# A change to a kernel

A Trainium2 kernel in Tile for eight cores. Each change is traced through the code before it is run; then its result is given, and at the end why.

## The inputs

From the reference program:

~~~python
kernel_name = 'mk_adaln_ffn_d1_seqx_r8_3888e0'
~~~

The reference program's inputs, by name, type and shape, before any split over the cores:

~~~text
x: bfloat16 [8, 128, 256]
cond_2048: bfloat16 [8, 256]
L0_cond_Wq: bfloat16 [128, 128]
L0_cond_Wk: bfloat16 [128, 128]
L0_cond_Wv: bfloat16 [128, 128]
L0_cond_b: bfloat16 [1]
L0_ffn_w_gate: bfloat16 [1024, 256]
L0_ffn_w_up: bfloat16 [1024, 256]
L0_ffn_w_down: bfloat16 [256, 1024]
L0_ffn_ln_weight: bfloat16 [1024]
~~~

## The kernel

This version passes the check below.

~~~python
import math
import concourse.bass as bass
import concourse.tile as tile
from concourse import mybir
from concourse.libnrt import CoreAddress, get_dma_mask_from_physical, logical_to_physical_core_id
BF = mybir.dt.bfloat16
F16 = mybir.dt.float16
F32 = mybir.dt.float32
ALU = mybir.AluOpType
ACT = mybir.ActivationFunctionType
AX = mybir.AxisListType
MAGIC = 1536.0
ALLC = ("core_a", "core_b", "hbm")
GROUPS = [list(range(8))]
SC = 1.0 / math.sqrt(8.0)
def input_shard_spec():
    return {
        "x": (ALLC, None, None),
        "cond_2048": (ALLC, None),
        "L0_ffn_w_gate": (ALLC, None),
        "L0_ffn_w_up": (ALLC, None),
        "L0_ffn_w_down": (None, ALLC),
    }
def kernel(tc: tile.TileContext, ins: dict, outs: list) -> None:
    nc = tc.nc
    out = outs[0]
    ET = mybir.EngineType
    with (
        tc.sbuf_pool(name="sb", bufs=1) as sb,
        tc.sbuf_pool(name="pp", bufs=5) as pp,
        tc.psum_pool(name="ps_t", bufs=1) as ps_t,
        tc.manual_schedule(),
    ):
        def t(shape, dt, name):
            return sb.tile(shape, dt, name=name)
        wk, wq, wv = (t([128, 128], BF, n) for n in ("wk", "wq", "wv"))
        xs = t([128, 256], BF, "xs")
        wg, wu = t([128, 256], BF, "wg"), t([128, 256], BF, "wu")
        wd = t([128, 2, 128], BF, "wd")
        mk = t([128, 2], BF, "mk")
        mrow = t([128, 256], BF, "mrow")
        lnw = t([128, 1024], BF, "lnw")
        every = t([128, 8, 3], F32, "every")
        qg, qu, qd = (t([128, 8, 256], BF, n) for n in ("qg", "qu", "qd"))
        parts_in = [(r0, r1, t([128, r1 - r0, 256], BF, "in%d" % r0)) for r0, r1 in ((1, 2), (2, 6), (6, 8))]
        nc.sync.dma_start(out=wq[:], in_=ins["L0_cond_Wq"][:, :])
        nc.sync.dma_start(out=wk[:], in_=ins["L0_cond_Wk"][:, :])
        nc.sync.dma_start(out=xs[:], in_=ins["x"][0, :, :])
        nc.sync.dma_start(out=wv[:], in_=ins["L0_cond_Wv"][:, :])
        nc.sync.dma_start(out=mk[:], in_=ins["cond_2048"][0, :].rearrange("(t p) -> p t", p=128))
        nc.sync.dma_start(out=wg[:], in_=ins["L0_ffn_w_gate"][:, :])
        nc.sync.dma_start(out=wu[:], in_=ins["L0_ffn_w_up"][:, :])
        nc.sync.dma_start(out=wd[:], in_=ins["L0_ffn_w_down"][:, :].rearrange("(t p) i -> p t i", p=128))
        nc.sync.dma_start(out=lnw[:], in_=ins["L0_ffn_ln_weight"][:].unsqueeze(0).broadcast_to([128, 1024]))
        nc.sync.dma_start(out=mrow[:], in_=ins["cond_2048"][0, :].unsqueeze(0).broadcast_to([128, 256]))
        onesb = t([128, 512], BF, "onesb")
        ones = t([128, 128], F32, "ones")
        dmy = t([128, 1], F32, "dmy")
        nc.vector.memset(onesb[:], 1.0)
        nc.vector.memset(ones[:], 1.0)
        nc.scalar.activation(dmy[:], ones[:, 0:1], ACT.Exp)
        ident, identh = t([128, 128], BF, "ident"), t([128, 128], F16, "identh")
        nc.gpsimd.affine_select(out=ident[:], in_=onesb[:, 0:128], pattern=[[-1, 128]], compare_op=ALU.is_equal,
                                fill=0.0, base=0, channel_multiplier=1)
        bm, bm0 = t([128, 8], F32, "bm"), t([128, 16], F32, "bm0")
        bm1, bo = t([128, 16], F32, "bm1"), t([128, 16], BF, "bo")
        nc.gpsimd.affine_select(out=bm0[:], in_=ones[:, 0:16], pattern=[[-8, 16]], compare_op=ALU.is_ge,
                                fill=0.0, base=0, channel_multiplier=1)
        nc.gpsimd.affine_select(out=bm1[:], in_=bm0[:], pattern=[[8, 16]], compare_op=ALU.is_ge,
                                fill=0.0, base=7, channel_multiplier=-1)
        nc.vector.tensor_tensor(bm[:], bm1[:, 0:8], bm1[:, 8:16], ALU.add)
        for _, _, d in parts_in:
            nc.vector.memset(d[:].bitcast(F32), 0.0)
        ph_m = t([128, 1], F32, "ph_m")
        nc.gpsimd.memset(ph_m[:], -0.5)
        nc.gpsimd.tensor_copy(bo[:], bm1[:])
        nc.gpsimd.tensor_copy(identh[:], ident[:])
        pw_ = ps_t.tile([128, 512], F32, name="warm", tag="d")
        def warm(n, cols=128):
            for _ in range(n):
                nc.tensor.matmul(pw_[:, 0:cols], lhsT=onesb[:, 0:128], rhs=onesb[:, 0:cols], start=True, stop=True)
        yn = t([128, 2, 128], BF, "yn")
        mean = t([128, 3], F32, "mean")
        with tc.collective(replica_groups=GROUPS, shared_outs=[every[:], qg[:], qu[:], qd[:]] + [d[:] for _, _, d in parts_in], sems=7) as cc:
            with tc.psum_pool(name="ps_s", bufs=2) as ps_s:
                warm(13)
                wkT, wqT, wvT = (t([128, 128], BF, n) for n in ("wkT", "wqT", "wvT"))
                pTq = ps_t.tile([128, 128], BF, name="pTq", tag="c")
                nc.tensor.transpose(pTq[:], wq[:], ident[:])
                nc.vector.tensor_copy(wqT[:], pTq[:])
                warm(2)
                pTk = ps_s.tile([128, 128], BF, name="pTk", tag="ps")
                nc.tensor.transpose(pTk[:], wk[:], ident[:])
                nc.vector.tensor_copy(wkT[:], pTk[:])
                warm(3)
                pK = [ps_t.tile([128, 128], F32, name="pK0", tag="b"), ps_s.tile([128, 128], F32, name="pK1", tag="ps")]
                pQ = ps_t.tile([128, 256], F32, name="pQ", tag="a")
                nc.tensor.matmul(pQ[:], lhsT=wqT[:], rhs=xs[:], start=True, stop=True)
                nc.tensor.matmul(pK[0][:], lhsT=wkT[:], rhs=xs[:, 0:128], start=True, stop=True)
                nc.tensor.matmul(pK[1][:], lhsT=wkT[:], rhs=xs[:, 128:256], start=True, stop=True)
                kT, qT = t([128, 256], BF, "kT"), t([128, 256], BF, "qT")
                km = t([128, 8, 256], BF, "km")
                nc.scalar.activation(qT[:], pQ[:], ACT.Copy)
                for k in range(2):
                    nc.vector.tensor_scalar(km[:, 0, k * 128 : (k + 1) * 128], pK[k][:], bm[:, 0:1], None, ALU.mult)
                pTv = ps_t.tile([128, 128], BF, name="pTv", tag="c")
                nc.tensor.transpose(pTv[:], wv[:], ident[:])
                warm(4)
                for k in range(2):
                    nc.vector.tensor_copy(kT[:, k * 128 : (k + 1) * 128], pK[k][:])
                nc.vector.tensor_copy(wvT[:], pTv[:])
                pe_tiles, ps_tiles = {}, {}
                def mask_k(eng, u):
                    eng.tensor_scalar(km[:, u, :], kT[:], bm[:, u : u + 1], 1.0, ALU.mult, ALU.mult)
                def s_mm(u):
                    ps = ps_s.tile([128, 2, 2, 256], F32, name="ps", tag="ps")
                    ps_tiles[u] = ps
                    for k in range(2):
                        for r in range(2):
                            nc.tensor.matmul(ps[:, r, k, :], lhsT=km[64 * r : 64 * r + 64, u, k * 128 : (k + 1) * 128],
                                             rhs=qT[64 * r : 64 * r + 64, :], start=True, stop=True, tile_position=(64 * r, 0))
                def s_exp(u):
                    pe = pp.tile([128, 2, 2, 256], BF, name="pe")
                    pe_tiles[u] = pe
                    nc.scalar.activation(pe[:], ps_tiles[u][:], ACT.Exp, scale=SC)
                va = t([128, 2, 16, 9], BF, "va")
                def s_pv(u, py):
                    for r in range(2):
                        for qt in range(2):
                            for k in range(2):
                                nc.tensor.matmul(py[:, qt, r, u if u < 6 else u - 6, :],
                                                 lhsT=pe_tiles[u][:, r, k, qt * 128 : (qt + 1) * 128],
                                                 rhs=va[:, k, 8 * r + u, :], start=(k == 0), stop=(k == 1))
                s_mm(0)
                s_exp(0)
                mask_k(nc.vector, 1)
                warm(3)
                mkf = t([128, 2], F32, "mkf")
                nc.gpsimd.tensor_copy(mkf[:], mk[:])
                for k in range(2):
                    nc.gpsimd.tensor_copy(va[:, k, :, 8:9], mk[:, k : k + 1].unsqueeze(2).broadcast_to([128, 16, 1]))
                mask_k(nc.gpsimd, 4)
                mask_k(nc.gpsimd, 5)
                pv = ps_t.tile([128, 2, 128], F32, name="pv", tag="b")
                for k in range(2):
                    nc.tensor.matmul(pv[:, k, :], lhsT=xs[:, k * 128 : (k + 1) * 128], rhs=wvT[:], start=True, stop=True)
                s_mm(1)
                s_exp(1)
                part, parts = t([128, 3], F32, "part"), t([128, 3], F32, "parts")
                nc.vector.tensor_reduce(part[:, 0:1], wg[:], axis=AX.X, op=ALU.add, apply_absolute_value=True)
                nc.vector.tensor_reduce(part[:, 1:2], wu[:], axis=AX.X, op=ALU.add, apply_absolute_value=True)
                mask_k(nc.vector, 2)
                nc.vector.tensor_reduce(part[:, 2:3], wd[:].rearrange("p a b -> p (a b)"), axis=AX.X, op=ALU.add, apply_absolute_value=True)
                pw = ps_t.tile([128, 768], BF, name="pw", tag="c")
                for i, w in enumerate((wg, wu)):
                    for k in range(2):
                        nc.tensor.transpose(pw[:, i * 256 + k * 128 : i * 256 + (k + 1) * 128], w[:, k * 128 : (k + 1) * 128], ident[:])
                for k in range(2):
                    nc.tensor.transpose(pw[:, 512 + k * 128 : 512 + (k + 1) * 128], wd[:, k, :], ident[:])
                s_mm(2)
                s_exp(2)
                psum_ = ps_t.tile([128, 3], F32, name="psum_", tag="a")
                nc.tensor.matmul(psum_[:], lhsT=ones[:], rhs=part[:], start=True, stop=True)
                nc.vector.tensor_copy(parts[:], psum_[:])
                cc.remote_dma_broadcast_einops(every[:], parts[:], remote_sem=cc.sems[0], repeat="R p f -> S p R f")
                mask_k(nc.vector, 3)
                for k in range(2):
                    nc.vector.tensor_scalar(va[:, k, :, 0:8], pv[:, k, :].rearrange("p (h d) -> p h d", d=8), mkf[:, k : k + 1], None, ALU.mult)
                sqk = t([128, 2, 256], BF, "sqk")
                nc.gpsimd.tensor_tensor(sqk[:, 0, :], kT[:], kT[:], ALU.mult)
                nc.gpsimd.tensor_tensor(sqk[:, 1, :], qT[:], qT[:], ALU.mult)
                mask_k(nc.gpsimd, 6)
                mask_k(nc.gpsimd, 7)
                chk, nbm = t([128, 2], BF, "chk"), t([128, 2], F32, "nbm")
                nc.gpsimd.tensor_tensor(nbm[:], mkf[:], mkf[:], ALU.mult)
                nc.gpsimd.tensor_tensor(nbm[:], nbm[:], mkf[:], ALU.subtract)
                nc.gpsimd.tensor_tensor(nbm[:], nbm[:], nbm[:], ALU.mult)
                nc.gpsimd.tensor_tensor(chk[:, 0:1], nbm[:, 0:1], nbm[:, 1:2], ALU.add)
                nc.gpsimd.tensor_tensor(chk[:, 1:2], mkf[:, 0:1], mkf[:, 1:2], ALU.add)
                cc.wait_inc(cc.sems[0], 16, acquire=[every[:]])
                py = ps_t.tile([128, 2, 2, 6, 9], F32, name="py", tag="a")
                warm(1, 384)
                tot, thr, nthr = (t([128, 3], F32, n) for n in ("tot", "thr", "nthr"))
                neg, tern = t([128, 768], BF, "neg"), t([128, 768], BF, "tern")
                nc.vector.tensor_reduce(tot[:], every[:].rearrange("p a b -> p b a"), axis=AX.X, op=ALU.add)
                nc.vector.tensor_scalar(mean[:], tot[:], 1.0 / 262144.0, 1e-5, ALU.mult, ALU.max)
                nc.vector.tensor_scalar(nthr[:], mean[:], -0.5, None, ALU.mult)
                nc.vector.tensor_scalar(thr[:], mean[:], 0.5, None, ALU.mult)
                def ternary(i, dst):
                    s = slice(i * 256, (i + 1) * 256)
                    nc.vector.tensor_scalar(neg[:, s], pw[:, s], nthr[:, i : i + 1], None, ALU.is_lt)
                    nc.vector.scalar_tensor_tensor(tern[:, s], pw[:, s], thr[:, i : i + 1], neg[:, s], ALU.is_gt, ALU.subtract)
                    cc.remote_dma_broadcast_einops(dst[:], tern[:, s], remote_sem=cc.sems[1 + i], repeat="R p f -> S p R f")
                ternary(0, qg)
                s_mm(3)
                s_exp(3)
                s_pv(0, py)
                warm(1, 384)
                s_mm(4)
                s_exp(4)
                s_pv(1, py)
                pn = ps_t.tile([16, 2, 256], F32, name="pn", tag="b")
                nc.tensor.matmul(pn[:], lhsT=bo[:], rhs=sqk[:], start=True, stop=True)
                mx, bad = t([16, 2], F32, "mx"), t([16, 1], BF, "bad")
                nc.vector.tensor_reduce(mx[:], pn[:], axis=AX.X, op=ALU.max)
                nc.vector.tensor_scalar(bad[:], mx[:, 0:1], mx[:, 1:2], 32768.0, ALU.mult, ALU.is_gt)
                ternary(1, qu)
                s_mm(5)
                s_exp(5)
                s_pv(2, py)
                warm(1, 256)
                s_mm(6)
                s_exp(6)
                pf = ps_t.tile([1, 2], F32, name="pf", tag="b")
                nc.tensor.matmul(pf[:, 0:1], lhsT=onesb[0:16, 0:1], rhs=bad[:], start=True, stop=False)
                nc.tensor.matmul(pf[:, 0:1], lhsT=onesb[:, 0:1], rhs=chk[:, 0:1], start=False, stop=True)
                nc.tensor.matmul(pf[:, 1:2], lhsT=onesb[:, 0:1], rhs=chk[:, 1:2], start=True, stop=True)
                s_pv(3, py)
                warm(1, 256)
                none, fli = t([1, 1], F32, "none"), t([1, 1], mybir.dt.int32, "fli")
                nc.vector.tensor_scalar(none[:], pf[:, 1:2], 0.5, None, ALU.is_lt)
                nc.vector.tensor_scalar(fli[:], pf[:, 0:1], none[:], 0.0, ALU.add, ALU.is_gt)
                ternary(2, qd)
                for i, dst in enumerate((qg, qu, qd)):
                    cc.wait_inc(cc.sems[1 + i], 16, acquire=[dst[:]])
                s_mm(7)
                s_exp(7)
                s_pv(4, py)
                s_pv(5, py)
                warm(1, 384)
                flag = nc.values_load(fli[0:1, 0:1], engines=[ET.PE, ET.Activation, ET.DVE], min_val=0, max_val=1,
                                      skip_runtime_bounds_check_because="the result of a comparison")
                py2 = ps_t.tile([128, 2, 2, 2, 9], F32, name="py2", tag="b")
                s_pv(6, py2)
                ynv = yn[:].rearrange("p q (r j d) -> p (q r) j d", j=8, d=8)
                def norm(src, js):
                    n = js.stop - js.start
                    rc = t([128, 4, n, 1], F32, "rc%d" % n)
                    sv = src[:].rearrange("p q r j d -> p (q r) j d")
                    nc.vector.reciprocal(rc[:], sv[:, :, :, 8:9])
                    nc.vector.tensor_tensor(ynv[:, :, js, :], sv[:, :, :, 0:8], rc[:].broadcast_to([128, 4, n, 8]), ALU.mult)
                def exact():
                    vr = t([128, 2, 16, 9], BF, "vr")
                    nm, mb = t([128, 256], F32, "nm"), t([128, 256], F32, "mb")
                    pv_ = ps_t.tile([128, 2, 128], F32, name="pv_", tag="c")
                    for k in range(2):
                        nc.tensor.matmul(pv_[:, k, :], lhsT=xs[:, k * 128 : (k + 1) * 128], rhs=wvT[:], start=True, stop=True)
                    nc.vector.memset(vr[:], 1.0)
                    for k in range(2):
                        nc.vector.tensor_copy(vr[:, k, :, 0:8], pv_[:, k, :].rearrange("p (h d) -> p h d", d=8))
                    nc.vector.tensor_scalar(nm[:], mrow[:], SC, None, ALU.mult)
                    nc.vector.tensor_scalar(mb[:], mrow[:], -1.0, 1e30, ALU.add, ALU.mult)
                    sm, pr, mm = t([128, 2, 256], F32, "sm"), t([128, 2, 256], BF, "pr"), t([128, 2], F32, "mm")
                    prT, rx = t([128, 2, 2, 128], BF, "prT"), t([128, 2, 1], F32, "rx")
                    for h in range(16):
                        r, u = h // 8, h % 8
                        ps = ps_s.tile([128, 2, 512], F32, name="psx", tag="ps")
                        for q in range(2):
                            nc.tensor.matmul(ps[:, 0, q * 256 : (q + 1) * 256], lhsT=qT[64 * r : 64 * r + 64, q * 128 : (q + 1) * 128],
                                             rhs=km[64 * r : 64 * r + 64, u, :], start=True, stop=True, tile_position=(64 * r, 0))
                        for q in range(2):
                            nc.vector.tensor_tensor(sm[:, q, :], ps[:, 0, q * 256 : (q + 1) * 256], nm[:], ALU.mult)
                            nc.vector.tensor_tensor(sm[:, q, :], sm[:, q, :], mb[:], ALU.add)
                        nc.vector.tensor_reduce(mm[:], sm[:], axis=AX.X, op=ALU.max, negate=True)
                        for q in range(2):
                            nc.scalar.activation(pr[:, q, :], sm[:, q, :], ACT.Exp, bias=mm[:, q : q + 1])
                        pt = ps_t.tile([128, 2, 2, 128], BF, name="pt", tag="c")
                        for q in range(2):
                            for k in range(2):
                                nc.tensor.transpose(pt[:, k, q, :], pr[:, q, k * 128 : (k + 1) * 128], ident[:])
                        nc.vector.tensor_copy(prT[:], pt[:])
                        px = ps[:, 1, 0:18].rearrange("p (q e) -> p q e", e=9)
                        for q in range(2):
                            for k in range(2):
                                nc.tensor.matmul(px[:, q, :], lhsT=prT[:, k, q, :], rhs=vr[:, k, h, :], start=(k == 0), stop=(k == 1))
                        nc.vector.reciprocal(rx[:], px[:, :, 8:9])
                        nc.vector.tensor_tensor(yn[:, :, 8 * h : 8 * h + 8], px[:, :, 0:8], rx[:].broadcast_to([128, 2, 8]), ALU.mult)
                norm(py, slice(0, 6))
                s_pv(7, py2)
                norm(py2, slice(6, 8))
                with tc.If(flag != 0, preferred_fallthrough_block=False):
                    exact()
            nc.scalar.activation(dmy[:], ones[:, 0:1], ACT.Silu)
            pyt = ps_t.tile([128, 256], BF, name="pyt", tag="c")
            warm(3)
            for q in range(2):
                nc.tensor.transpose(pyt[:, q * 128 : (q + 1) * 128], yn[:, q, :], ident[:])
            warm(16)
            am, dx, sx = (t([128, 1], F32, n) for n in ("am", "dx", "sx"))
            nc.vector.tensor_reduce(am[:], pyt[:], axis=AX.X, op=ALU.max, apply_absolute_value=True)
            nc.vector.tensor_scalar(dx[:], am[:], 1e-5, 1.0 / 127.0, ALU.max, ALU.mult)
            nc.vector.reciprocal(sx[:], dx[:])
            xm = [t([128, 128], F16, "xm%d" % k) for k in range(2)]
            xqT = [t([128, 128], BF, "xqT%d" % k) for k in range(2)]
            pxt = [ps_t.tile([128, 128], F16, name="pxt%d" % k, tag="ab"[k]) for k in range(2)]
            for k in range(2):
                nc.vector.tensor_scalar(xm[k][:], pyt[:, k * 128 : (k + 1) * 128], sx[:], MAGIC, ALU.mult, ALU.add)
            for k in range(2):
                nc.tensor.transpose(pxt[k][:], xm[k][:], identh[:])
            warm(4)
            for k in range(2):
                nc.vector.tensor_scalar(xqT[k][:], pxt[k][:], MAGIC, None, ALU.subtract)
            ag, aue, raue, epsa, md = (t([128, 1], F32, n) for n in ("ag", "aue", "raue", "epsa", "md"))
            nc.gpsimd.tensor_scalar(ag[:], dx[:], mean[:, 0:1], 1.0, ALU.mult, ALU.mult)
            nc.gpsimd.tensor_scalar(aue[:], dx[:], mean[:, 1:2], 127e5, ALU.mult, ALU.mult)
            nc.vector.reciprocal(raue[:], aue[:])
            nc.gpsimd.tensor_scalar(epsa[:], raue[:], raue[:], 1e-6, ALU.mult, ALU.mult)
            nc.gpsimd.tensor_scalar(md[:], mean[:, 2:3], 1.0 / 127e5, 1.0, ALU.mult, ALU.mult)
            si, hp, sq = (t([128, 1024], BF, n) for n in ("si", "hp", "sq"))
            hl = t([128, 1025], BF, "hl")
            ss = t([128, 2], F32, "ss")
            with tc.psum_pool(name="ps_f", bufs=1, reuse_waits="tile") as ps_f:
                C = [slice(c * 256, (c + 1) * 256) for c in range(4)]
                pgu = {}
                where = {(0, 0): (ps_t, "c"), (0, 1): (ps_t, "a"), (3, 0): (ps_t, "b"), (3, 1): (ps_t, "c")}
                for pair in (((0, 0), (1, 0)), ((0, 1),), ((1, 1),), ((2, 0),), ((3, 0),), ((2, 1),), ((3, 1),)):
                    for c, w in pair:
                        pool, tag = where.get((c, w), (ps_f, "f%d%d" % (c, w)))
                        pgu[c, w] = pool.tile([128, 256], F32, name="pgu%d%d" % (c, w), tag=tag)
                    for k in range(2):
                        for c, w in pair:
                            nc.tensor.matmul(pgu[c, w][:].rearrange("p (a b) -> p a b", b=128), lhsT=xqT[k][:],
                                             rhs=(qg, qu)[w][:, 2 * c : 2 * c + 2, k * 128 : (k + 1) * 128], start=(k == 0), stop=(k == 1))
                def silu(c):
                    nc.scalar.activation(si[:, C[c]], pgu[c, 0][:], ACT.Silu, scale=ag[:])
                def hprod(c):
                    nc.vector.tensor_tensor(hp[:, C[c]], si[:, C[c]], pgu[c, 1][:], ALU.mult)
                def square(c):
                    h = slice(c * 512, (c + 1) * 512)
                    nc.scalar.activation(sq[:, h], hp[:, h], ACT.Square, scale=1.0 / (32.0 * 127e5), accum_out=ss[:, c : c + 1])
                def hln(c, eng):
                    eng.tensor_tensor(hl[:, C[c]], hp[:, C[c]], lnw[:, C[c]], ALU.mult)
                for c in range(4):
                    silu(c)
                hprod(0)
                hprod(1)
                hln(1, nc.gpsimd)
                square(0)
                hln(0, nc.vector)
                hprod(2)
                hln(2, nc.gpsimd)
                hprod(3)
                square(1)
                nc.vector.tensor_reduce(hl[:, 1024:1025], hl[:, C[0]], axis=AX.X, op=ALU.max, apply_absolute_value=True)
                hln(3, nc.vector)
                v0, v, lim, lmd = (t([128, 1], F32, n) for n in ("v0", "v", "lim", "lmd"))
                nc.gpsimd.tensor_tensor(v0[:], ss[:, 0:1], epsa[:], ALU.add)
                nc.gpsimd.tensor_tensor(v[:], v0[:], ss[:, 1:2], ALU.add)
                nc.gpsimd.tensor_tensor(lim[:], v[:], ph_m[:], ALU.pow)
                nc.gpsimd.tensor_tensor(lmd[:], lim[:], md[:], ALU.mult)
                nc.gpsimd.memset(parts[:], 0.0)
                nc.gpsimd.memset(tern[:, 0:768:256], 0.0)
                am2, ram, dq, sh, od = (t([128, 1], F32, n) for n in ("am2", "ram", "dq", "sh", "od"))
                nc.vector.tensor_reduce(am2[:], hl[:, 256:1025], axis=AX.X, op=ALU.max, apply_absolute_value=True)
                nc.vector.reciprocal(ram[:], am2[:])
                nc.vector.tensor_scalar(sh[:], ram[:], 127.0, lim[:], ALU.mult, ALU.min)
                hm = [t([128, 256], F16, "hm%d" % c) for c in range(4)]
                hqT = [t([128, 256], BF, "hqT%d" % c) for c in range(4)]
                phT = [ps_t.tile([128, 256], F16, name="ph0", tag="a")]
                phT += [ps_f.tile([128, 256], F16, name="ph%d" % c, tag="f%d%d" % k) for c, k in ((1, (1, 0)), (2, (1, 1)), (3, (2, 0)))]
                warm(32)
                for c in range(3):
                    nc.vector.tensor_scalar(hm[c][:], hl[:, C[c]], sh[:], MAGIC, ALU.mult, ALU.add)
                nc.scalar.activation(hm[3][:], hl[:, C[3]], ACT.Copy, scale=sh[:], bias=MAGIC)
                for c in (0, 1, 3, 2):
                    for o in range(2):
                        nc.tensor.transpose(phT[c][:, o * 128 : (o + 1) * 128], hm[c][:, o * 128 : (o + 1) * 128], identh[:])
                for c in (0, 1, 2):
                    nc.vector.tensor_scalar(hqT[c][:], phT[c][:], MAGIC, None, ALU.subtract)
                nc.scalar.activation(hqT[3][:], phT[3][:], ACT.Copy, bias=-MAGIC)
                nc.vector.reciprocal(dq[:], sh[:])
                nc.vector.tensor_tensor(od[:], dq[:], lmd[:], ALU.mult)
                res = t([128, 256], BF, "res")
                po = [ps_t.tile([128, 128], F32, name="po%d" % hf, tag="bd"[hf]) for hf in range(2)]
                for hf, rs in ((0, (0, 1, 2, 3)), (1, (0,)), (0, (6, 7, 4, 5)), (1, (1, 2, 3, 6, 7, 4, 5))):
                    for r in rs:
                        nc.tensor.matmul(po[hf][:], lhsT=hqT[r // 2][:, (r % 2) * 128 : (r % 2 + 1) * 128],
                                         rhs=qd[:, r, hf * 128 : (hf + 1) * 128], start=(r == 0), stop=(r == 5))
                for hf in range(2):
                    s = slice(hf * 128, (hf + 1) * 128)
                    nc.vector.scalar_tensor_tensor(res[:, s], po[hf][:], od[:], xs[:, s], ALU.mult, ALU.add)
            for arm in tc.SwitchCoreId([ET.Pool]):
                rank = arm.logical % 8
                peers = [logical_to_physical_core_id(arm.logical - rank + r, arm.node_id_4) for r in range(8)]
                masks = [get_dma_mask_from_physical(p, peers[0]) for p in peers]
                if rank:
                    to = CoreAddress.from_physical(peers[0])
                    r0, dst, sem = next((r0, d, m) for (r0, r1, d), m in zip(parts_in, cc.sems[4:]) if r0 <= rank < r1)
                    for s in (slice(0, 256),) if rank >= 6 else (slice(0, 128), slice(128, 256)):
                        cc.remote_dma(dst[:, rank - r0, s], res[:, s], remote_sem=sem,
                                      pid=to.pnc, routing_id=to.rid, dma_engine_mask=masks[rank])
                else:
                    for (r0, r1, d), sem in zip(parts_in, cc.sems[4:]):
                        cc.wait_inc(sem, (1 if r0 == 6 else 2) * sum(m.bit_count() for m in masks[r0:r1]), acquire=[d[:]])
        nc.sync.dma_start(out=out[0, :, :], in_=res[:])
        for r0, r1, d in parts_in:
            nc.sync.dma_start(out=out[r0:r1, :, :].rearrange("b c t -> c b t"), in_=d[:])
~~~

## The check

Each version is built for the chip and then run in the instruction-level simulator with its race detector on. The run must end, and the outputs must be finite and agree with the reference within bounds. A version can fail by a data race, a semaphore race, a deadlock, NaN or inf, wrong values, a read of memory that it has not written, or a refusal by the build. The simulator fills memory that was never written with NaN and refuses most reads of bytes that still belong to an earlier tile. Tile gives a tile its slot at its first write; tiles of one tag take their slots in the order in which the code first writes them, while other ready work may be reordered; a deadlock over slots is found when the kernel is built. The race detector takes semaphore waits and drains, with what follows from them, as order. Queue order serves between TensorE's matmuls and transposes, except in the row-tile case below; on another engine it does not order a compute instruction's write after an earlier compute instruction's read, whatever the distance. It also counts as data races, when nothing orders them, two engines on one PSUM bank and 32-partition quadrant, reads included; two matmuls from different row tiles of one tiling mode into one bank and quadrant; and two Pool instructions in which different Q7 cores both read or both write the same 16 partitions, the cores being counted from each operand's start partition. A wait on an engine's compute instruction covers its earlier compute instructions. Most reads of SBUF or PSUM bytes last written under another tensor's name are refused, padding included.

## Change 1, to the kernel above

~~~diff
--- before.py
+++ after.py
@@ -44,7 +44,7 @@
         qg, qu, qd = (t([128, 8, 256], BF, n) for n in ("qg", "qu", "qd"))
         parts_in = [(r0, r1, t([128, r1 - r0, 256], BF, "in%d" % r0)) for r0, r1 in ((1, 2), (2, 6), (6, 8))]
         nc.sync.dma_start(out=wq[:], in_=ins["L0_cond_Wq"][:, :])
-        nc.sync.dma_start(out=wk[:], in_=ins["L0_cond_Wk"][:, :])
+        nc.scalar.dma_start(out=wk[:], in_=ins["L0_cond_Wk"][:, :])
         nc.sync.dma_start(out=xs[:], in_=ins["x"][0, :, :])
         nc.sync.dma_start(out=wv[:], in_=ins["L0_cond_Wv"][:, :])
         nc.sync.dma_start(out=mk[:], in_=ins["cond_2048"][0, :].rearrange("(t p) -> p t", p=128))
@@ -88,7 +88,6 @@
                 pTq = ps_t.tile([128, 128], BF, name="pTq", tag="c")
                 nc.tensor.transpose(pTq[:], wq[:], ident[:])
                 nc.vector.tensor_copy(wqT[:], pTq[:])
-                warm(2)
                 pTk = ps_s.tile([128, 128], BF, name="pTk", tag="ps")
                 nc.tensor.transpose(pTk[:], wk[:], ident[:])
                 nc.vector.tensor_copy(wkT[:], pTk[:])
@@ -103,38 +102,47 @@
                 nc.scalar.activation(qT[:], pQ[:], ACT.Copy)
                 for k in range(2):
                     nc.vector.tensor_scalar(km[:, 0, k * 128 : (k + 1) * 128], pK[k][:], bm[:, 0:1], None, ALU.mult)
+                    nc.scalar.activation(kT[:, k * 128 : (k + 1) * 128], pK[k][:], ACT.Copy)
                 pTv = ps_t.tile([128, 128], BF, name="pTv", tag="c")
                 nc.tensor.transpose(pTv[:], wv[:], ident[:])
-                warm(4)
-                for k in range(2):
-                    nc.vector.tensor_copy(kT[:, k * 128 : (k + 1) * 128], pK[k][:])
-                nc.vector.tensor_copy(wvT[:], pTv[:])
+                warm(3)
                 pe_tiles, ps_tiles = {}, {}
                 def mask_k(eng, u):
                     eng.tensor_scalar(km[:, u, :], kT[:], bm[:, u : u + 1], 1.0, ALU.mult, ALU.mult)
                 def s_mm(u):
-                    ps = ps_s.tile([128, 2, 2, 256], F32, name="ps", tag="ps")
-                    ps_tiles[u] = ps
+                    if u == 0:
+                        ps = [ps_s.tile([128, 2, 256], F32, name="ps", tag="ps"), ps_t.tile([128, 2, 256], F32, name="ps0", tag="a")]
+                        ps_tiles[u] = [p[:] for p in ps]
+                    else:
+                        ps = ps_s.tile([128, 2, 2, 256], F32, name="ps", tag="ps")
+                        ps_tiles[u] = [ps[:, k] for k in range(2)]
                     for k in range(2):
                         for r in range(2):
-                            nc.tensor.matmul(ps[:, r, k, :], lhsT=km[64 * r : 64 * r + 64, u, k * 128 : (k + 1) * 128],
+                            nc.tensor.matmul(ps_tiles[u][k][:, r, :], lhsT=km[64 * r : 64 * r + 64, u, k * 128 : (k + 1) * 128],
                                              rhs=qT[64 * r : 64 * r + 64, :], start=True, stop=True, tile_position=(64 * r, 0))
+                    ps_tiles[u] = ps
                 def s_exp(u):
                     pe = pp.tile([128, 2, 2, 256], BF, name="pe")
                     pe_tiles[u] = pe
-                    nc.scalar.activation(pe[:], ps_tiles[u][:], ACT.Exp, scale=SC)
+                    if u == 0:
+                        for k in range(2):
+                            nc.scalar.activation(pe[:, k], ps_tiles[u][k][:], ACT.Exp, scale=SC)
+                    else:
+                        nc.scalar.activation(pe[:], ps_tiles[u][:], ACT.Exp, scale=SC)
                 va = t([128, 2, 16, 9], BF, "va")
-                def s_pv(u, py):
+                def s_pv(u, py, j):
                     for r in range(2):
                         for qt in range(2):
                             for k in range(2):
-                                nc.tensor.matmul(py[:, qt, r, u if u < 6 else u - 6, :],
-                                                 lhsT=pe_tiles[u][:, r, k, qt * 128 : (qt + 1) * 128],
+                                nc.tensor.matmul(py[:, qt, r, j, :],
+                                                 lhsT=pe_tiles[u][:, k, r, qt * 128 : (qt + 1) * 128],
                                                  rhs=va[:, k, 8 * r + u, :], start=(k == 0), stop=(k == 1))
                 s_mm(0)
                 s_exp(0)
                 mask_k(nc.vector, 1)
-                warm(3)
+                nc.vector.tensor_copy(wvT[:], pTv[:])
+                s_mm(1)
+                s_exp(1)
                 mkf = t([128, 2], F32, "mkf")
                 nc.gpsimd.tensor_copy(mkf[:], mk[:])
                 for k in range(2):
@@ -144,13 +152,12 @@
                 pv = ps_t.tile([128, 2, 128], F32, name="pv", tag="b")
                 for k in range(2):
                     nc.tensor.matmul(pv[:, k, :], lhsT=xs[:, k * 128 : (k + 1) * 128], rhs=wvT[:], start=True, stop=True)
-                s_mm(1)
-                s_exp(1)
                 part, parts = t([128, 3], F32, "part"), t([128, 3], F32, "parts")
                 nc.vector.tensor_reduce(part[:, 0:1], wg[:], axis=AX.X, op=ALU.add, apply_absolute_value=True)
+                mask_k(nc.vector, 2)
                 nc.vector.tensor_reduce(part[:, 1:2], wu[:], axis=AX.X, op=ALU.add, apply_absolute_value=True)
-                mask_k(nc.vector, 2)
                 nc.vector.tensor_reduce(part[:, 2:3], wd[:].rearrange("p a b -> p (a b)"), axis=AX.X, op=ALU.add, apply_absolute_value=True)
+                mask_k(nc.vector, 3)
                 pw = ps_t.tile([128, 768], BF, name="pw", tag="c")
                 for i, w in enumerate((wg, wu)):
                     for k in range(2):
@@ -163,7 +170,6 @@
                 nc.tensor.matmul(psum_[:], lhsT=ones[:], rhs=part[:], start=True, stop=True)
                 nc.vector.tensor_copy(parts[:], psum_[:])
                 cc.remote_dma_broadcast_einops(every[:], parts[:], remote_sem=cc.sems[0], repeat="R p f -> S p R f")
-                mask_k(nc.vector, 3)
                 for k in range(2):
                     nc.vector.tensor_scalar(va[:, k, :, 0:8], pv[:, k, :].rearrange("p (h d) -> p h d", d=8), mkf[:, k : k + 1], None, ALU.mult)
                 sqk = t([128, 2, 256], BF, "sqk")
@@ -194,29 +200,28 @@
                 ternary(0, qg)
                 s_mm(3)
                 s_exp(3)
-                s_pv(0, py)
-                warm(1, 384)
+                s_pv(0, py, 0)
+                warm(1, 256)
                 s_mm(4)
                 s_exp(4)
-                s_pv(1, py)
+                s_pv(1, py, 1)
+                s_mm(5)
+                s_exp(5)
                 pn = ps_t.tile([16, 2, 256], F32, name="pn", tag="b")
                 nc.tensor.matmul(pn[:], lhsT=bo[:], rhs=sqk[:], start=True, stop=True)
                 mx, bad = t([16, 2], F32, "mx"), t([16, 1], BF, "bad")
                 nc.vector.tensor_reduce(mx[:], pn[:], axis=AX.X, op=ALU.max)
                 nc.vector.tensor_scalar(bad[:], mx[:, 0:1], mx[:, 1:2], 32768.0, ALU.mult, ALU.is_gt)
                 ternary(1, qu)
-                s_mm(5)
-                s_exp(5)
-                s_pv(2, py)
+                s_pv(2, py, 2)
                 warm(1, 256)
                 s_mm(6)
                 s_exp(6)
+                s_pv(3, py, 3)
                 pf = ps_t.tile([1, 2], F32, name="pf", tag="b")
                 nc.tensor.matmul(pf[:, 0:1], lhsT=onesb[0:16, 0:1], rhs=bad[:], start=True, stop=False)
                 nc.tensor.matmul(pf[:, 0:1], lhsT=onesb[:, 0:1], rhs=chk[:, 0:1], start=False, stop=True)
                 nc.tensor.matmul(pf[:, 1:2], lhsT=onesb[:, 0:1], rhs=chk[:, 1:2], start=True, stop=True)
-                s_pv(3, py)
-                warm(1, 256)
                 none, fli = t([1, 1], F32, "none"), t([1, 1], mybir.dt.int32, "fli")
                 nc.vector.tensor_scalar(none[:], pf[:, 1:2], 0.5, None, ALU.is_lt)
                 nc.vector.tensor_scalar(fli[:], pf[:, 0:1], none[:], 0.0, ALU.add, ALU.is_gt)
@@ -225,17 +230,18 @@
                     cc.wait_inc(cc.sems[1 + i], 16, acquire=[dst[:]])
                 s_mm(7)
                 s_exp(7)
-                s_pv(4, py)
-                s_pv(5, py)
+                s_pv(4, py, 4)
+                s_pv(5, py, 5)
                 warm(1, 384)
                 flag = nc.values_load(fli[0:1, 0:1], engines=[ET.PE, ET.Activation, ET.DVE], min_val=0, max_val=1,
                                       skip_runtime_bounds_check_because="the result of a comparison")
-                py2 = ps_t.tile([128, 2, 2, 2, 9], F32, name="py2", tag="b")
-                s_pv(6, py2)
+                py2 = ps_t.tile([128, 2, 2, 1, 9], F32, name="py2", tag="b")
+                s_pv(6, py2, 0)
+                py3 = ps_t.tile([128, 2, 2, 1, 9], F32, name="py3", tag="c")
                 ynv = yn[:].rearrange("p q (r j d) -> p (q r) j d", j=8, d=8)
                 def norm(src, js):
                     n = js.stop - js.start
-                    rc = t([128, 4, n, 1], F32, "rc%d" % n)
+                    rc = t([128, 4, n, 1], F32, "rc%d" % js.start)
                     sv = src[:].rearrange("p q r j d -> p (q r) j d")
                     nc.vector.reciprocal(rc[:], sv[:, :, :, 8:9])
                     nc.vector.tensor_tensor(ynv[:, :, js, :], sv[:, :, :, 0:8], rc[:].broadcast_to([128, 4, n, 8]), ALU.mult)
@@ -276,12 +282,13 @@
                         nc.vector.reciprocal(rx[:], px[:, :, 8:9])
                         nc.vector.tensor_tensor(yn[:, :, 8 * h : 8 * h + 8], px[:, :, 0:8], rx[:].broadcast_to([128, 2, 8]), ALU.mult)
                 norm(py, slice(0, 6))
-                s_pv(7, py2)
-                norm(py2, slice(6, 8))
+                norm(py2, slice(6, 7))
+                s_pv(7, py3, 0)
+                norm(py3, slice(7, 8))
                 with tc.If(flag != 0, preferred_fallthrough_block=False):
                     exact()
             nc.scalar.activation(dmy[:], ones[:, 0:1], ACT.Silu)
-            pyt = ps_t.tile([128, 256], BF, name="pyt", tag="c")
+            pyt = ps_t.tile([128, 256], BF, name="pyt", tag="a")
             warm(3)
             for q in range(2):
                 nc.tensor.transpose(pyt[:, q * 128 : (q + 1) * 128], yn[:, q, :], ident[:])
@@ -292,7 +299,7 @@
             nc.vector.reciprocal(sx[:], dx[:])
             xm = [t([128, 128], F16, "xm%d" % k) for k in range(2)]
             xqT = [t([128, 128], BF, "xqT%d" % k) for k in range(2)]
-            pxt = [ps_t.tile([128, 128], F16, name="pxt%d" % k, tag="ab"[k]) for k in range(2)]
+            pxt = [ps_t.tile([128, 128], F16, name="pxt%d" % k, tag="bc"[k]) for k in range(2)]
             for k in range(2):
                 nc.vector.tensor_scalar(xm[k][:], pyt[:, k * 128 : (k + 1) * 128], sx[:], MAGIC, ALU.mult, ALU.add)
             for k in range(2):
@@ -312,7 +319,7 @@
             with tc.psum_pool(name="ps_f", bufs=1, reuse_waits="tile") as ps_f:
                 C = [slice(c * 256, (c + 1) * 256) for c in range(4)]
                 pgu = {}
-                where = {(0, 0): (ps_t, "c"), (0, 1): (ps_t, "a"), (3, 0): (ps_t, "b"), (3, 1): (ps_t, "c")}
+                where = {(0, 0): (ps_t, "a"), (0, 1): (ps_t, "c"), (3, 0): (ps_t, "b"), (3, 1): (ps_t, "a")}
                 for pair in (((0, 0), (1, 0)), ((0, 1),), ((1, 1),), ((2, 0),), ((3, 0),), ((2, 1),), ((3, 1),)):
                     for c, w in pair:
                         pool, tag = where.get((c, w), (ps_f, "f%d%d" % (c, w)))
@@ -356,7 +363,7 @@
                 nc.vector.tensor_scalar(sh[:], ram[:], 127.0, lim[:], ALU.mult, ALU.min)
                 hm = [t([128, 256], F16, "hm%d" % c) for c in range(4)]
                 hqT = [t([128, 256], BF, "hqT%d" % c) for c in range(4)]
-                phT = [ps_t.tile([128, 256], F16, name="ph0", tag="a")]
+                phT = [ps_t.tile([128, 256], F16, name="ph0", tag="c")]
                 phT += [ps_f.tile([128, 256], F16, name="ph%d" % c, tag="f%d%d" % k) for c, k in ((1, (1, 0)), (2, (1, 1)), (3, (2, 0)))]
                 warm(32)
                 for c in range(3):
~~~

### Trace

1. Hunks in order.
 - The load of `wk` moves from `nc.sync` to `nc.scalar`.
 - `warm(2)` goes.
 - `kT` is now written by two ScalarE Copies from `pK[k]` instead of two VectorE copies. The `wvT` copy moves below `mask_k(nc.vector, 1)`, and `warm(4)` becomes `warm(3)`.
 - `s_mm`: the score tile is indexed `[:, k][:, r, :]` instead of `[:, r, k, :]`. For u = 0 it is two tiles, one on tag "ps" and one on `ps_t` tag "a".
 - `s_exp` is split for u = 0. `s_pv` reads `pe[:, k, r, ...]` and takes a column `j`.
 - `s_mm(1)`/`s_exp(1)` move up, the masks are interleaved with the reductions, `s_mm(5)` moves up, and the `pf` matmuls move below `s_pv(3, py, 3)`.
 - `py2` shrinks to one column, a new `py3` takes tag "c", and the `rc` names use `js.start`.
 - `pyt`, `pxt`, four `pgu` entries and `ph0` trade tags a, b and c.

2. The `wk` load. The ACT queue can issue plain DMAs by HWDGE. The write of `wk` is tracked, so the transpose of `wk` waits for it. This closes.

3. `kT` by ScalarE. Could VectorE's `km[:, 0, ...]` read of `pK[k]` and ScalarE's Copy of the same tile meet in one bank? Both touch all four quadrants of one bank. Tile keeps any same-bank pair of two different engines within a tensor in order, reads included, so a semaphore separates them. `mask_k` reads `kT` as a tracked RAW dependency on ACT. The ScalarE output is bf16 in SBUF, which is legal.

4. Layout of scores against probabilities. For u ≥ 1, `ps_tiles[u] = [ps[:, k] for k in range(2)]`, then element `[k][:, r, :]` is `ps[:, k, r, :]`. After the loops `ps_tiles[u] = ps` restores the tile, so `s_exp` copies the order to `pe[:, k, r, :]`. `s_pv` reads `pe_tiles[u][:, k, r, qt*128:...]`. For u = 0, `pe[:, k]` takes `ps[k]`, shape [128, 2, 256] on both sides. The indices agree.

5. Banks of the new score tile. F32 [128, 2, 2, 256] is 4096 bytes per partition, two banks. The old index `[:, r, k, :]` has offset r·2048 + k·1024, so row tile r = 0 wrote bank 0 and r = 1 wrote bank 1. The new index has offset k·2048 + r·1024. Trips for u = 1:
 - k = 0, r = 0: row tile (0, 0), bank 0, bytes 0–1023.
 - k = 0, r = 1: row tile (64, 0), bank 0, bytes 1024–2047.
 - k = 1, r = 0: row tile (0, 0), bank 1, bytes 0–1023.
 - k = 1, r = 1: row tile (64, 0), bank 1, bytes 1024–2047.

 For u = 0 each [128, 2, 256] F32 tile is 2048 bytes, one bank, and both r land in that one bank as well. At u = 7 the result is the same as at u = 1.

6. Are those two writes ordered? The operands are `km[64 * r : 64 * r + 64, ...]` and `qT[64 * r : 64 * r + 64, :]` with `tile_position=(64 * r, 0)`: K = 64, two row tiles of one tiling mode. The output covers 128 partitions, so all four quadrants are shared. No instruction lies between r = 0 and r = 1, and no other engine's result is consumed between them that could carry a wait. The Trainium skill's PSUM page states that different row tiles may not access one PSUM bank at the same time, that software has to synchronise them, and that such writes raise the collision error. Queue order serves between TensorE's matmuls and transposes except here. Tile gives two TensorE instructions queue order only, and asks for a separate PSUM tile per row tile. The columns are disjoint, but the rule is by bank and quadrant. Nothing closes this: a bank conflict between adjacent matmuls, from `s_mm(0)` on.

7. Did the earlier code have the same pattern elsewhere? In `exact`, `r = h // 8` is fixed within a head, so both q matmuls share one row tile. The old `s_mm` had one bank per row tile. The conflict is therefore new.

8. Space and slots. `ps_s` stays at two slots of 4 KiB, four banks. `ps_t` has four tags of at most 2 KiB, four banks. The total is eight, so the build has room.
 - Tag "ps": pTk, pK1, the u = 0 tile (after `wkT` is copied), the u = 1 tile (after pK1's reads), and so on.
 - Tag "a": pQ, ps0, psum_, py, pyt, pgu00, pgu31. ps0 follows the `qT` read of pQ, and psum_ follows `s_exp(0)`.
 - Tag "c": pTq, pTv, pw, py3, pv_/pt in the `If`, pxt1, pgu01, ph0. py3 is first written at `s_pv(7, py3, 0)`, after `ternary(2, qd)` has read pw.
 - Tag "b": pK0, pv, pn, pf, py2, pxt0, pgu30, po0. py2's write follows the reads of pf.

 In each case the release depends only on earlier work, so no slot cycle appears.

9. `py2` and `py3`. `norm(py2, slice(6, 7))` reads the bank on tag "b" while `s_pv(7, py3, 0)` writes "c", so the banks differ. The `rc` names become rc0, rc6 and rc7, all distinct. `sv[:, :, :, 8:9]` is [128, 4, 1, 1] for n = 1, matching `rc`. The six columns of `py` get j = 0..5 and all are written before `norm`.

10. Moved matmuls. `pf` still reads `bad` and `chk` after their writers, and its flag is loaded later. `va[:, k, :, 0:8]` is written before `s_pv(0, py, 0)`. `wvT` is copied before the `pv` matmuls. The semaphores and their counts are untouched.

11. Weighing. The layout is consistent, so values would not betray the change, and slots and space fit. The conflict of step 6 is structural: two neighbouring matmuls on different row tiles, one bank, all quadrants, no wait, on every schedule, first at `s_mm(0)`. The forecast is that the race detector reports a PSUM conflict there.

Verdict before the run: it fails with a data race (chance of passing: 4 in 100).

### Result

The version failed with a data race.

~~~text
concourse.bass_interp.WorkerRaceCondition: Worker process crashed during simulation: 1 (exit code 1), 2 (exit code 1), 3 (exit code 1), 4 (exit code 1), 5 (exit code 1), 6 (exit code 1), 7 (exit code 1), 8 (exit code 1)
Worker 1 raised bass_rust.PsumBankConflict: PSUM bank conflict (core 0): PE WRITE(ps_209) and the earlier PE WRITE(ps_209) both use PSUM bank 4, partitions 0-31, and nothing orders them: the earlier instruction is PE instruction #52 and engine PE is only synchronized with PE instructions through #40. PSUM collision: two Tensor Engine matmuls from different row tiles (stationary operands at SBUF partitions 0 and 64, tiling mode 64x128) write the same PSUM bank quadrant (partitions 0-127 and 0-127) without ordering. The PE array runs different row tiles of one tiling mode concurrently; on trn2 t [cut]
Prior Instruction I-211 :  PE Matmult wait:S[Activation_88]>=2 out=[dt.float32@ps_209_set:[[512, 128], [1, 256]]] in=[dt.bfloat16@qT_196_set:[[256, 64], [1, 256]], dt.bfloat16@km_197_set:[[2048, 64], [1, 128]]] start_tensor_calc=True stop_tensor_calc=True tile_size=(64, 128) tile_position=(0, 0) ldweights=False  layer=timed_kernel
Current Instruction I-212 :  PE Matmult out=[dt.float32@ps_209_set+256:[[512, 128], [1, 256]]] in=[dt.bfloat16@qT_196_set+16384:[[256, 64], [1, 256]], dt.bfloat16@km_197_set+131072:[[2048, 64], [1, 128]]] start_tensor_calc=True stop_tensor_calc=True tile_size=(64, 128) tile_position=(64, 0) ldweights=False  update:S[PE_88]+=5 layer=timed_kernel
Prior Instruction Traceback:
File "kernel.py", line 140, in kernel
s_mm(0)
File "kernel.py", line 121, in s_mm
nc.tensor.matmul(ps_tiles[u][k][:, r, :], lhsT=km[64 * r : 64 * r + 64, u, k * 128 : (k + 1) * 128],
~~~

## Trying a fix

Steps 5 and 6 found this: I-211 and I-212, from `s_mm(0)`, write `ps_209` at offsets 0 and 256 in bank 4 from row tiles (0, 0) and (64, 0). Each row tile needs its own bank, for every u, and `s_pv` needs the matching index order.

~~~diff
--- before.py
+++ after.py
@@ -119,5 +119,5 @@
                     for k in range(2):
                         for r in range(2):
-                            nc.tensor.matmul(ps_tiles[u][k][:, r, :], lhsT=km[64 * r : 64 * r + 64, u, k * 128 : (k + 1) * 128],
+                            nc.tensor.matmul(ps_tiles[u][r][:, k, :], lhsT=km[64 * r : 64 * r + 64, u, k * 128 : (k + 1) * 128],
                                              rhs=qT[64 * r : 64 * r + 64, :], start=True, stop=True, tile_position=(64 * r, 0))
                     ps_tiles[u] = ps
@@ -136,5 +136,5 @@
                             for k in range(2):
                                 nc.tensor.matmul(py[:, qt, r, j, :],
-                                                 lhsT=pe_tiles[u][:, k, r, qt * 128 : (qt + 1) * 128],
+                                                 lhsT=pe_tiles[u][:, r, k, qt * 128 : (qt + 1) * 128],
                                                  rhs=va[:, k, 8 * r + u, :], start=(k == 0), stop=(k == 1))
                 s_mm(0)
~~~

The outer index of the score tile now selects r, so each bank gets one row tile, for u = 0 as for the rest. The split Exp copies one r per instruction, and `s_pv` reads `[:, r, k]`, so the values agree. No tile changes its size, and the early `ps0` on tag "a" remains. The risk left is a second fault among the exchanged tags or in `py3` that the first conflict hid; their reads appear to release each slot in time. Chance of passing: 88 in 100.

The patched version passed the check.

The run confirms the cure: each row tile now has its own bank, and the values agree. It was not run on a chip. No order is added. The two Exps of u = 0 and `ps0` remain, but the split goes by `r`. With `k` as the outer loop, the first Exp needs the third matmul, so the split by key half is given up; `r` as the outer loop would let it follow the second.

## Why change 1 failed

The Trainium skill's PSUM page decides the case: different row tiles must not access one PSUM bank at the same time, and software has to synchronise them. Before the change `ps[:, r, k, :]` gave r = 0 the first bank and r = 1 the second.

A chip would be harmed too: the same page measured error 1004 for such writes at four or more fp32 columns per matmul, and here there are 256.

The trace in hindsight. The forecast was right. Step 6 decided it, on the bytes worked out in step 5; recounted, 2048 bytes per u = 0 tile and 4096 bytes per later tile hold.

Step 7 correctly names the protection in the passing code, one bank per row tile, and its claim that `exact` keeps one row tile per head holds, since `r = h // 8`.

The patched version keeps the other moved pieces and passed with them: the ScalarE `kT` copies (step 3), the tags with the u = 0 use of "a" (step 8), the `j` column (step 9) and the moved matmuls (step 10). They were run together, so no run tested one of them alone.

One count is false and nothing turns on it: step 1 speaks of four `pgu` entries that trade tags, but only three change, (0, 0), (0, 1) and (3, 1), while (3, 0) stays on "b". Step 8 lists the new tags correctly.

To carry over. When a change reorders the indices of a PSUM tile written by row-tiled matmuls, compute the bank of each output per row tile, and check that no two matmuls from different row tiles of one tiling mode, adjacent or not, write one bank and quadrant without a wait or an explicit drain that orders them, even at disjoint columns.
